# A change to a kernel

A Trainium2 kernel in Tile for eight cores. Each change is traced through the code before it is run; then its result is given, and at the end why.

## The reference

~~~python
import numpy as np
import jax
import jax.numpy as jnp
def _softmax(x, axis=-1):
    return jax.nn.softmax(x, axis=axis)
def _gelu(x):
    return jax.nn.gelu(x, approximate=True)
def _silu(x):
    return jax.nn.silu(x)
def _sigmoid(x):
    return jax.nn.sigmoid(x)
def _layernorm(x, axis=-1, eps=1e-05):
    m = jnp.mean(x, axis=axis, keepdims=True)
    v = jnp.var(x, axis=axis, keepdims=True)
    return (x - m) / jnp.sqrt(v + eps)
def _scatter_add(tgt, idx, src, axis=0):
    return tgt.at[idx].add(src)
def _segment_sum(src, seg, n):
    return jax.ops.segment_sum(src, seg, n)
kernel_name = 'mk_metaformer_d1_conv_nchw256_r4_142b62'
def setup_float32(seed: int=0):
    np.random.seed(seed)
    _w = jnp.asarray
    def _rec_inputs():
        import jax
        import jax.numpy as jnp
        _gk = jax.random.key(0)
        x = -0.0003929 + 0.9999 * jax.random.normal(jax.random.fold_in(_gk, 1), (16, 64, 32, 32), jnp.float32)
        return x
    x = _rec_inputs()
    def _L0_conv_setup():
        import jax, jax.numpy as jnp
        import numpy as np
        from jax import lax
        DN = ('NCHW', 'OHWI', 'NCHW')
        key = jax.random.key(0)
        k1, k2 = jax.random.split(key)
        N, C_IN, H, W, C_OUT, K = (16, 64, 32, 32, 64, 3)
        x = jax.random.normal(k1, (N, C_IN, H, W), dtype=jnp.float32)
        stdv = 1.0 / np.sqrt(C_IN * K * K)
        weight = jax.random.uniform(k2, (C_OUT, K, K, C_IN), dtype=jnp.float32, minval=-stdv, maxval=stdv)
        return {'x': x, 'weight': weight}
    _L0_conv_all = _L0_conv_setup()
    _L0_conv_in = {k: v for k, v in _L0_conv_all.items() if k in ('weight',)}
    del _L0_conv_all
    def _L0_ffn_setup():
        import math
        import jax, jax.numpy as jnp
        import numpy as np
        CAPACITY_FACTOR = 1.25
        TOP_K = 2
        LN_EPS = 1e-05
        def _layer_norm(x, gamma, beta):
            mu = jnp.mean(x, axis=-1, keepdims=True)
            var = jnp.var(x, axis=-1, keepdims=True)
            return (x - mu) * jax.lax.rsqrt(var + LN_EPS) * gamma + beta
        key = jax.random.key(0)
        ks = jax.random.split(key, 4)
        B, S, D, F, E = (8, 1024, 64, 128, 8)
        x = jax.random.normal(ks[0], (B, S, D), dtype=jnp.float32)
        Wr = jax.random.normal(ks[1], (D, E), dtype=jnp.float32) / np.sqrt(D)
        br = jnp.zeros((E,), jnp.float32)
        W1 = jax.random.normal(ks[2], (E, D, F), dtype=jnp.float32) / np.sqrt(D)
        b1 = jnp.zeros((E, F), jnp.float32)
        W2 = jax.random.normal(ks[3], (E, F, D), dtype=jnp.float32) / np.sqrt(F)
        b2 = jnp.zeros((E, D), jnp.float32)
        gamma = jnp.ones((D,), jnp.float32)
        beta = jnp.zeros((D,), jnp.float32)
        return {'x': x, 'Wr': Wr, 'br': br, 'W1': W1, 'b1': b1, 'W2': W2, 'b2': b2, 'gamma': gamma, 'beta': beta}
    _L0_ffn_all = _L0_ffn_setup()
    _L0_ffn_in = {k: v for k, v in _L0_ffn_all.items() if k in ('Wr', 'br', 'W1', 'b1', 'W2', 'b2', 'gamma', 'beta')}
    del _L0_ffn_all
    return {'x': x, 'L0_conv_weight': _L0_conv_in['weight'], 'L0_ffn_Wr': _L0_ffn_in['Wr'], 'L0_ffn_br': _L0_ffn_in['br'], 'L0_ffn_W1': _L0_ffn_in['W1'], 'L0_ffn_b1': _L0_ffn_in['b1'], 'L0_ffn_W2': _L0_ffn_in['W2'], 'L0_ffn_b2': _L0_ffn_in['b2'], 'L0_ffn_gamma': _L0_ffn_in['gamma'], 'L0_ffn_beta': _L0_ffn_in['beta']}
def reference_float32(x, L0_conv_weight, L0_ffn_Wr, L0_ffn_br, L0_ffn_W1, L0_ffn_b1, L0_ffn_W2, L0_ffn_b2, L0_ffn_gamma, L0_ffn_beta):
    import jax
    import jax.numpy as jnp
    def _L0_conv_ref(x, weight):
        import jax, jax.numpy as jnp
        import numpy as np
        from jax import lax
        DN = ('NCHW', 'OHWI', 'NCHW')
        xb = jnp.sign(x)
        wb = jnp.sign(weight)
        conv_sum = lax.conv_general_dilated(xb, wb, window_strides=(1, 1), padding=[(1, 1), (1, 1)], dimension_numbers=DN)
        xpad = jnp.pad(xb, ((0, 0), (0, 0), (0, 0), (1, 1)))
        xprod = xpad[..., :-2] * xpad[..., 1:-1] * xpad[..., 2:]
        wprod = jnp.prod(wb, axis=2)[:, :, None, :]
        conv_prod = lax.conv_general_dilated(xprod, wprod, window_strides=(1, 1), padding=[(1, 1), (0, 0)], dimension_numbers=DN)
        return 0.5 * (conv_sum - conv_prod)
    def _L0_ffn_ref(x, Wr, br, W1, b1, W2, b2, gamma, beta):
        import math
        import jax, jax.numpy as jnp
        import numpy as np
        CAPACITY_FACTOR = 1.25
        TOP_K = 2
        LN_EPS = 1e-05
        def _layer_norm(x, gamma, beta):
            mu = jnp.mean(x, axis=-1, keepdims=True)
            var = jnp.var(x, axis=-1, keepdims=True)
            return (x - mu) * jax.lax.rsqrt(var + LN_EPS) * gamma + beta
        B, S, D = x.shape
        E = Wr.shape[1]
        N = B * S
        K = TOP_K
        logits = jnp.mean(x, axis=1) @ Wr + br
        routing_weights = jax.nn.softmax(logits, axis=-1)
        capacity = float(math.ceil(N * CAPACITY_FACTOR / E))
        expected_loads = routing_weights.sum(axis=0) * (N / B)
        scale = jnp.where(expected_loads > capacity, capacity / expected_loads, 1.0)
        routing_weights = jax.nn.softmax(routing_weights * scale, axis=-1)
        rw_tok = jnp.broadcast_to(routing_weights[:, None, :], (B, S, E)).reshape(N, E)
        top_w, top_i = jax.lax.top_k(rw_tok, K)
        top_w = jax.nn.softmax(top_w, axis=-1)
        xf = x.reshape(N, D)
        h = jax.nn.gelu(jnp.einsum('nd,edf->enf', xf, W1) + b1[:, None, :], approximate=False)
        y = jnp.einsum('enf,efd->end', h, W2) + b2[:, None, :]
        w_dense = jnp.zeros((N, E), x.dtype).at[jnp.arange(N)[:, None], top_i].add(top_w)
        out = jnp.einsum('ne,end->nd', w_dense, y).reshape(B, S, D)
        out = _layer_norm(out + x, gamma, beta)
        return out
    def _gn(v, G=32, eps=1e-05):
        B_, C_, H_, W_ = v.shape
        g = v.reshape(B_, G, C_ // G, H_, W_)
        m = jnp.mean(g, axis=(2, 3, 4), keepdims=True)
        s = jnp.var(g, axis=(2, 3, 4), keepdims=True)
        return ((g - m) / jnp.sqrt(s + eps)).reshape(v.shape)
    def _ln_c(v, eps=1e-06):
        m = jnp.mean(v, axis=1, keepdims=True)
        s = jnp.var(v, axis=1, keepdims=True)
        return (v - m) / jnp.sqrt(s + eps)
    def _ln_t(v, eps=1e-05):
        m = jnp.mean(v, axis=-1, keepdims=True)
        s = jnp.var(v, axis=-1, keepdims=True)
        return (v - m) / jnp.sqrt(s + eps)
    def _to_tokens(v):
        B_, C_, H_, W_ = v.shape
        return v.reshape(B_, C_, H_ * W_).transpose(0, 2, 1)
    def _from_tokens(t, like):
        B_, C_, H_, W_ = like.shape
        return t.transpose(0, 2, 1).reshape(B_, C_, H_, W_)
    x = x + _L0_conv_ref(_ln_c(x), L0_conv_weight)
    t = _to_tokens(x)
    t = t + _L0_ffn_ref(_ln_t(t), L0_ffn_Wr, L0_ffn_br, L0_ffn_W1, L0_ffn_b1, L0_ffn_W2, L0_ffn_b2, L0_ffn_gamma, L0_ffn_beta)
    x = _from_tokens(t, x)
    return x
_drawn_inputs = setup_float32
def setup_float32(seed=0):
    import zlib
    import numpy as np
    out = dict(_drawn_inputs(seed))
    spreads = {'L0_ffn_br': (0.0, 0.1),
     'L0_ffn_b1': (0.0, 0.8),
     'L0_ffn_b2': (0.0, 0.8),
     'L0_ffn_gamma': (1.0, 0.6),
     'L0_ffn_beta': (0.0, 0.8)}
    factors = {'L0_ffn_Wr': 8.0}
    for name, (base, spread) in spreads.items():
        noise = np.random.default_rng([zlib.crc32(name.encode()), seed]).standard_normal(out[name].shape)
        drawn = base * np.exp(spread * noise) if base else spread * noise
        out[name] = jnp.asarray(drawn.astype(out[name].dtype))
    for name, factor in factors.items():
        out[name] = (out[name] * factor).astype(out[name].dtype)
    return out
def setup_inputs():
    return {k: jnp.asarray(v).astype(jnp.bfloat16) for k, v in setup_float32(0).items()}
def reference(**inputs):
    out = reference_float32(**{k: v.astype(jnp.float32) for k, v in inputs.items()})
    return jax.tree.map(lambda v: v.astype(jnp.bfloat16), out)
~~~

## The kernel

This version passes the check below.

~~~python
import concourse.bass as bass
import concourse.tile as tile
from concourse import mybir
from concourse.libnrt import PhysicalAddress, get_dma_mask_from_physical, logical_to_physical_core_id
F32 = mybir.dt.float32
BF = mybir.dt.bfloat16
I32 = mybir.dt.int32
U32 = mybir.dt.uint32
ACT = mybir.ActivationFunctionType
ALU = mybir.AluOpType
AX = mybir.AxisListType
ET = mybir.EngineType
GROUPS = [list(range(8))]
WARM = (19, 2, 3, 3, 4)
PIECES = [(0, 0, 256), (0, 256, 256), (1, 0, 256), (1, 256, 256)]
def input_shard_spec():
    return {"x": (("core_a", "core_b", "hbm"), None, None, None)}
def kernel(tc, ins, outs):
    nc = tc.nc
    out = outs[0]
    V, S, P, G = nc.vector, nc.scalar, nc.tensor, nc.gpsimd
    x_d = ins["x"][:, :, :, :].rearrange("n c h w -> (n c) (h w)")
    with tc.sbuf_pool(name="sb", bufs=1) as sb, tc.psum_pool(name="ps", bufs=1) as ps, tc.manual_schedule():
        uid = [0]
        def T(shape, dt, name):
            return sb.tile(shape, dt, name=name, tag=name)
        def PB(shape, dt, bank):
            uid[0] += 1
            return ps.tile(shape, dt, name=f"ps{uid[0]}", tag=f"ps{uid[0]}", offset=2048 * bank)
        half = lambda h: slice(64 * h, 64 * h + 64)
        xs = T([128, 1024], BF, "xs")
        wraw = T([64, 9, 64], BF, "wraw")
        w1z = [T([128, 8, 128], BF, f"w1z{h}") for h in range(2)]
        wr = T([128, 16], BF, "wr")
        gam = T([128, 1], BF, "gam")
        bet = T([1, 2, 64], BF, "bet")
        w2 = T([128, 8, 64], BF, "w2")
        b1r = T([8, 128], BF, "b1r")
        b2r = T([8, 64], BF, "b2r")
        brb = T([1, 2, 8], BF, "brb")
        rwall = T([8, 16], F32, "rwall")
        NP = len(PIECES)
        every = [T([128, 8, n], BF, f"every{k}") for k, (_, _, n) in enumerate(PIECES)]
        mine = [e[:, 0, :] for e in every]
        X0 = 17 * 32
        nc.scalar.dma_start(out=wraw[:], in_=ins["L0_conv_weight"][:, :, :, :].rearrange("o a b i -> o (a b) i"))
        nc.sync.dma_start(out=xs[:, 0:X0], in_=x_d[:, 0:X0])
        nc.sync.dma_start(out=xs[:, X0:1024], in_=x_d[:, X0:1024])
        S.preload_act_table_set("natural_log_exp_and_others")
        warm = T([128, 512], BF, "warm")
        V.memset(warm[:], 0.0)
        V.memset(wr[:], 0.0)
        for h in range(2):
            nc.sync.dma_start(out=wr[half(h), 8 * h:8 * h + 8], in_=ins["L0_ffn_Wr"][:, :])
        for h in range(2):
            nc.sync.dma_start(out=brb[:, h, :], in_=ins["L0_ffn_br"][:].unsqueeze(0))
        nc.sync.dma_start(out=w2[:], in_=ins["L0_ffn_W2"][:, :, :].rearrange("e f d -> f e d"))
        nc.sync.dma_start(out=b2r[:], in_=ins["L0_ffn_b2"][:, :])
        nc.sync.dma_start(out=b1r[:], in_=ins["L0_ffn_b1"][:, :])
        for h in range(2):
            nc.sync.dma_start(out=bet[:, h, :], in_=ins["L0_ffn_beta"][:].unsqueeze(0))
        for h in range(2):
            nc.sync.dma_start(out=w1z[h][half(h)], in_=ins["L0_ffn_W1"][:, :, :].rearrange("e d f -> d e f"))
        for h in range(2):
            nc.sync.dma_start(out=gam[half(h), :], in_=ins["L0_ffn_gamma"][:].unsqueeze(1))
        with tc.collective(replica_groups=GROUPS, shared_outs=[rwall[:], *[e[:] for e in every]], sems=1 + NP) as cc:
            ident = T([128, 128], BF, "ident")
            G.memset(ident[:], 0.0)
            G.affine_select(out=ident[:], in_=ident[:], compare_op=ALU.not_equal, fill=1.0, base=0,
                            pattern=[[-1, 128]], channel_multiplier=1)
            cneg = T([128, 128], BF, "cneg")
            V.memset(cneg[:], 0.0)
            for h in range(2):
                V.memset(cneg[half(h), half(h)], -1.0 / 64)
            bones = T([128, 2], BF, "bones")
            V.memset(bones[:], 0.0)
            for h in range(2):
                V.memset(bones[half(h), h:h + 1], 1.0 / 64)
            onesb = T([1, 512], BF, "onesb")
            V.memset(onesb[:], 1.0)
            onesf = T([1, 128], F32, "onesf")
            V.memset(onesf[:], 1.0)
            eps8 = T([1, 8], F32, "eps8")
            V.memset(eps8[:], 1e-5)
            capf = T([8, 128], F32, "capf")
            V.memset(capf[:], 1024.0 / 2560.0)
            cm = T([128, 128], BF, "cm")
            V.tensor_tensor(cm[:], cneg[:], ident[:], ALU.add)
            ci = T([64, 2, 2, 64], BF, "ci")
            for k in range(2):
                V.tensor_scalar(ci[:, k, 0], cm[:64, :64], 0.5 - k, None, ALU.mult)
                V.tensor_scalar(ci[:, k, 1], ident[:64, :64], 0.5 - k, None, ALU.mult)
            xb = T([128, 34, 34], BF, "xb")
            xp = T([128, 34, 32], BF, "xp")
            G.memset(xb[:, 0, :], 0.0)
            G.memset(xb[:, 33, :], 0.0)
            G.memset(xb[:, 1:33, 0:1], 0.0)
            G.memset(xb[:, 1:33, 33:34], 0.0)
            G.memset(xp[:, 0, :], 0.0)
            G.memset(xp[:, 33, :], 0.0)
            id38 = T([128, 128], BF, "id38")
            G.tensor_scalar(id38[:], ident[:], 0.375, None, ALU.mult)
            G.tensor_scalar(wr[:], wr[:], 1.0 / 1024, None, ALU.mult)
            for h in range(2):
                G.memset(w1z[h][half(1 - h)], 0.0)
            b2d = T([8, 2, 64], BF, "b2d")
            for h in range(2):
                G.tensor_copy(b2d[:, h, :], b2r[:])
            w2a = T([128, 8, 32], F32, "w2a")
            G.tensor_tensor(w2a[:], w2[:, :, 0:32], w2[:, :, 32:64], ALU.add)
            n = 16
            while n:
                G.tensor_tensor(w2a[:, :, 0:n], w2a[:, :, 0:n], w2a[:, :, n:2 * n], ALU.add)
                n //= 2
            w2m = T([128, 8], F32, "w2m")
            G.tensor_scalar(w2m[:], w2a[:, :, 0], 1.0 / 64, None, ALU.mult)
            w2c = T([128, 8, 64], BF, "w2c")
            G.tensor_tensor(w2c[:], w2[:], w2m[:].unsqueeze(2).broadcast_to([128, 8, 64]), ALU.subtract)
            gamf = T([128, 1], F32, "gamf")
            G.tensor_copy(gamf[:], gam[:])
            wm_ps = PB([128, 512], F32, 7)
            def busy(n, dst, cols=128):
                for _ in range(n):
                    P.matmul(dst[:, 0:cols], warm[:, 0:128], warm[:, 0:cols], start=True, stop=True)
            busy(WARM[0], wm_ps)
            sg = T([64, 12, 64], BF, "sg")
            gp = T([64, 9, 64], BF, "gp")
            sgv = sg[:, 0:9].rearrange("o (a b) i -> o a b i", a=3)
            p1 = T([128, 32, 32], BF, "p1")
            c_ps = [PB([128, 16, 32], F32, 4 + k) for k in range(2)]
            cv = [c[:].rearrange("p a b -> p (a b)") for c in c_ps]
            P.matmul(cv[0], cm[:], xs[:, 0:512], start=True, stop=True)
            P.matmul(cv[1][:, 0:32], cm[:], xs[:, 512:X0], start=True, stop=True)
            busy(WARM[1], wm_ps)
            P.matmul(cv[1][:, 32:512], cm[:], xs[:, X0:1024], start=True, stop=True)
            busy(WARM[2], wm_ps)
            S.activation(sg[:, 0:3], wraw[:, 0:3], ACT.Sign)
            V.tensor_scalar(gp[:, 3:9], wraw[:, 3:9], 0.0, None, ALU.is_gt)
            V.scalar_tensor_tensor(sg[:, 3:9], wraw[:, 3:9], 0.0, gp[:, 3:9], ALU.is_lt, ALU.subtract)
            S.activation(xb[:, 1:17, 1:33], c_ps[0][:], ACT.Sign)
            S.activation(xb[:, 17:18, 1:33], c_ps[1][:, 0:1, :], ACT.Sign)
            V.tensor_tensor(sg[:, 9:12], sgv[:, :, 0], sgv[:, :, 1], ALU.mult)
            V.tensor_tensor(sg[:, 9:12], sg[:, 9:12], sgv[:, :, 2], ALU.mult)
            wtc_ps = PB([128, 12, 64], F32, 0)
            wtr_ps = [PB([128, n, 64], F32, b) for n, b in ((8, 2), (4, 3))]
            wtc = T([128, 12, 64], BF, "wtc")
            wtr = T([128, 12, 64], BF, "wtr")
            def wtrans(dst, which, t):
                for f in range(2):
                    P.matmul(dst[half(f)], sg[:, t], ci[:, 1 if 3 <= t <= 9 else 0, which], start=True, stop=True)
            for t in range(12):
                wtrans(wtc_ps[:, t], 0, t)
            busy(WARM[3], wm_ps)
            V.tensor_copy(wtc[:, 0:4], wtc_ps[:, 0:4])
            S.activation(wtc[:, 4:8], wtc_ps[:, 4:8], ACT.Copy)
            S.activation(wtc[:, 8:12], wtc_ps[:, 8:12], ACT.Copy)
            S.activation(xb[:, 18:33, 1:33], c_ps[1][:, 1:16, :], ACT.Sign)
            for a, b in ((0, 17), (17, 32)):
                V.tensor_tensor(p1[:, a:b, :], xb[:, a + 1:b + 1, 0:32], xb[:, a + 1:b + 1, 2:34], ALU.mult)
                V.tensor_tensor(xp[:, a + 1:b + 1, :], p1[:, a:b, :], xb[:, a + 1:b + 1, 1:33], ALU.mult)
            def raw_weights():
                for t in range(12):
                    wtrans(wtr_ps[0][:, t] if t < 8 else wtr_ps[1][:, t - 8], 1, t)
                V.tensor_copy(wtr[:, 0:8], wtr_ps[0][:])
                S.activation(wtr[:, 8:12], wtr_ps[1][:], ACT.Copy)
            def conv(dst, w, center, q, taps):
                for t in taps:
                    for h in range(2):
                        for f in range(2):
                            r0 = 16 * q + 8 * f
                            if t == 0:
                                lhsT = center[half(h), half(h)]
                                rhs = xs[half(h), r0 * 32:r0 * 32 + 256].rearrange("p (a b) -> p a b", b=32)
                            elif t < 10:
                                kh, kw = divmod(t - 1, 3)
                                lhsT = w[half(h), t - 1, :]
                                rhs = xb[half(h), r0 + kh:r0 + kh + 8, kw:kw + 32]
                            else:
                                lhsT = w[half(h), t - 1, :]
                                rhs = xp[half(h), r0 + t - 10:r0 + t - 2, :]
                            P.matmul(dst[h][half(f)], lhsT, rhs, start=(t == 0 and w is wtc), stop=(t == 12), skip_group_check=True)
            c2_ps = [[PB([128, 8, 32], F32, (6 if q == 0 else 4) + h) for h in range(2)] for q in range(2)]
            x2_ps = [PB([128, 2, 8, 32], F32, h) for h in range(2)]
            x2v = [[x2_ps[h][:, q] for h in range(2)] for q in range(2)]
            sm = PB([128, 512], F32, 3)
            v2_ps = [sm[:, 8 * q:8 * q + 8] for q in range(2)]
            g_ps = [PB([128, 64], F32, 6)[:] for q in range(2)]
            lgt = PB([128, 24], F32, 7)
            lg_ps = lgt[:, 0:16]
            ld_ps = lgt[:, 16:24]
            b_ps = PB([128, 24], F32, 2)[:]
            c2b = T([128, 2, 512], BF, "c2b")
            sq2 = T([128, 2, 512], BF, "sq2")
            lv = T([128, 2, 8], F32, "lv")
            rr2 = T([128, 2, 8], BF, "rr2")
            gb = T([128, 2, 8, 8], BF, "gb")
            xt = T([128, 2, 512], BF, "xt")
            def variance(dst, blocks):
                P.matmul(dst[:, 0:2 * len(blocks)], onesf[:], eps8[:, 0:2 * len(blocks)], start=True, stop=False, skip_group_check=True)
                for j, b in enumerate(blocks):
                    P.matmul(dst[:, 2 * j:2 * j + 2], b, bones[:], start=False, stop=True, skip_group_check=True)
            def evac(q):
                src = [c2_ps[q][h][:].rearrange("p a b -> p (a b)") for h in range(2)]
                cs = slice(q * 256, q * 256 + 256)
                S.activation(sq2[:, 0, cs], src[0], ACT.Square)
                V.tensor_copy(c2b[:, 1, cs], src[1])
                V.tensor_copy(c2b[:, 0, cs], src[0])
                S.activation(sq2[:, 1, cs], src[1], ACT.Square)
            def stats(q):
                at = [(h, q * 256 + b * 128) for h in range(2) for b in range(2)]
                variance(v2_ps[q], [sq2[:, h, c:c + 128] for h, c in at])
                S.activation(lv[:, q], v2_ps[q], ACT.Ln)
                S.activation(rr2[:, q], lv[:, q], ACT.Exp, scale=-0.5)
                for j, (h, c) in enumerate(at):
                    P.matmul(g_ps[q][:, 16 * j:16 * j + 16], c2b[:, h, c:c + 128], wr[:], start=True, stop=True, skip_group_check=True)
                V.tensor_copy(gb[:, q].rearrange("p a b -> p (a b)"), g_ps[q])
            def logits(q):
                if q == 0:
                    P.matmul(lg_ps, onesb[:, 0:128], brb[:].rearrange("p a b -> p (a b)"), start=True, stop=False, skip_group_check=True)
                for j in range(8):
                    h = j // 4
                    P.matmul(lg_ps[:, 8 * h:8 * h + 8], rr2[:, q, j:j + 1].broadcast_to([128, 128]), gb[:, q, j, :],
                             start=False, stop=(q == 1 and j == 7), skip_group_check=True)
            b1T = T([128, 8], F32, "b1T")
            b2T = T([128, 8], BF, "b2T")
            b2c = T([128, 8], F32, "b2c")
            conv(c2_ps[0], wtc, cm, 0, range(13))
            raw_weights()
            evac(0)
            conv(c2_ps[1], wtc, cm, 1, range(8))
            P.matmul(b_ps[:, 0:8], b1r[:], ident[:8, :8], start=True, stop=True, skip_group_check=True)
            P.matmul(b_ps[:, 8:16], b2d[:].rearrange("e h d -> e (h d)"), ident[:8, :8], start=True, stop=True, skip_group_check=True)
            stats(0)
            S.activation(b1T[:], b_ps[:, 0:8], ACT.Copy)
            S.activation(b2T[:], b_ps[:, 8:16], ACT.Copy)
            conv(c2_ps[1], wtc, cm, 1, range(8, 13))
            evac(1)
            logits(0)
            P.matmul(b_ps[:, 16:24], cm[:], b2T[:], start=True, stop=True, skip_group_check=True)
            S.activation(b2c[:], b_ps[:, 16:24], ACT.Copy)
            for h in range(2):
                P.matmul(x2_ps[h][:].rearrange("p q a b -> p (q a b)"), bet[:].rearrange("a b c -> a (b c)"), onesb[:],
                         start=True, stop=False, skip_group_check=True)
            conv(x2v[0], wtr, ident, 0, range(2))
            stats(1)
            conv(x2v[0], wtr, ident, 0, range(2, 5))
            logits(1)
            m1 = T([128, 2], F32, "m1")
            V.tensor_reduce(m1[:], lg_ps.rearrange("p (a b) -> p a b", a=2), AX.X, ALU.max, negate=True)
            ee = T([128, 2, 8], F32, "ee")
            ss = T([128, 2], F32, "ss")
            for h in range(2):
                S.activation(ee[:, h], lg_ps[:, 8 * h:8 * h + 8], ACT.Exp, bias=m1[:, h:h + 1], accum_out=ss[:, h:h + 1])
            rs = T([128, 2], F32, "rs")
            V.reciprocal(rs[:], ss[:])
            rw = T([128, 2, 8], F32, "rw")
            V.tensor_tensor(rw[:], ee[:], rs[:].unsqueeze(2).broadcast_to([128, 2, 8]), ALU.mult)
            inc = cc.remote_dma_broadcast_einops(rwall[:], rw[0:1].rearrange("p a b -> p (a b)"), remote_sem=cc.sems[0],
                                                 repeat="R p f -> S (R p) f")
            def bcast(dst, r, cols, idn):
                for b, js in enumerate(cols):
                    for f in range(2):
                        P.matmul(dst[half(f), b * 128:(b + 1) * 128], r[:, js + f:js + f + 1].broadcast_to([128, 64]), idn[:],
                                 start=True, stop=True)
            rr2f = rr2[:].rearrange("p a b -> p (a b)")
            rb_ps = [PB([128, 512], F32, b) for b in (2, 6)]
            for h in range(2):
                bcast(rb_ps[h][:], rr2f, [4 * h, 4 * h + 2, 8 + 4 * h, 8 + 4 * h + 2], ident)
                V.tensor_tensor(xt[:, h], c2b[:, h], rb_ps[h][:], ALU.mult)
            conv(x2v[0], wtr, ident, 0, range(5, 13))
            conv(x2v[1], wtr, ident, 1, range(6))
            S.preload_act_table(ACT.Gelu)
            cc.wait_inc(cc.sems[0], inc, acquire=[rwall[:]])
            for h in range(2):
                P.matmul(ld_ps, capf[:], rwall[:, 8 * h:8 * h + 8], start=(h == 0), stop=(h == 1), skip_group_check=True)
            conv(x2v[1], wtr, ident, 1, range(6, 13))
            wm_ps = PB([128, 512], F32, 6)
            busy(WARM[4], wm_ps)
            rc = T([128, 8], F32, "rc")
            V.reciprocal(rc[:], ld_ps)
            z = T([128, 2, 8], F32, "z")
            V.scalar_tensor_tensor(z[:], rc[:].unsqueeze(1).broadcast_to([128, 2, 8]), 1.0, rw[:], ALU.min, ALU.mult)
            m8 = T([128, 2, 8], F32, "m8")
            ix = T([128, 2, 8], U32, "ix")
            regs = {}
            for h in range(2):
                V.max(m8[:, h], z[:, h])
            for h in range(2):
                V.max_index(ix[:, h], m8[:, h], z[:, h])
            d8 = T([128, 2, 8], F32, "d8")
            V.tensor_tensor(d8[:], m8[:], m8[:, :, 0:1].broadcast_to([128, 2, 8]), ALU.subtract)
            t8 = T([128, 2, 8], F32, "t8")
            S.activation(t8[:], d8[:], ACT.Tanh, scale=0.5)
            def load_regs(h, engine):
                _, vals = nc.values_load_multi_w_load_instructions(
                    ix[0:1, h, 0:2], engines={engine}, min_val=0, max_val=7,
                    skip_runtime_bounds_check_because="max_index over 8 values gives 0..7")
                regs[engine, h] = vals
            load_regs(0, ET.DVE)
            load_regs(1, ET.Pool)
            nt = T([128, 2, 8], F32, "nt")
            rn = T([128, 2, 8], F32, "rn")
            e8 = T([128, 2, 8], F32, "e8")
            s8 = T([128, 2], F32, "s8")
            q8 = T([128, 2], F32, "q8")
            dp = T([128, 2], F32, "dp")
            th = T([128, 2], F32, "th")
            tw = T([128, 2, 2], F32, "tw")
            w2s = T([128, 2, 2, 64], BF, "w2s")
            b2s = T([128, 2], F32, "b2s")
            b2t = T([128, 2], F32, "b2t")
            b2u = T([128, 2], F32, "b2u")
            hb = [[T([128, 2, n], BF, f"hb{k}_{s}") for s in range(2)] for k, (_, _, n) in enumerate(PIECES)]
            sq3 = [T([128, n], BF, f"sqc{k}") for k, (_, _, n) in enumerate(PIECES)]
            u = [T([128, n], BF, f"u{k}") for k, (_, _, n) in enumerate(PIECES)]
            ny = T([128, NP, 8], F32, "ny")
            na = T([128, NP, 8], F32, "na")
            nw = T([128, NP, 8], F32, "nw")
            r3 = T([128, NP, 8], BF, "r3")
            y_ps = [PB([128, n], F32, (2, 6)[k % 2]) for k, (_, _, n) in enumerate(PIECES)]
            v3 = [PB([128, 8], F32, 3)[:] for k in range(NP)]
            r_ps = [PB([128, n], F32, 7) for k, (_, _, n) in enumerate(PIECES)]
            h_ps = {}
            def mm1(k, s):
                h, c0, n = PIECES[k]
                h_ps[k, s] = PB([128, 2, 256], F32, (4, 5)[s])
                for f in range(2):
                    P.matmul(h_ps[k, s][:, f, 0:n], w1z[f][:, bass.ds(regs[ET.PE, h][s], 1), :].rearrange("p a f -> p (a f)"),
                             xt[:, h, c0:c0 + n], start=True, stop=True)
            def gelu(k, s):
                h, c0, n = PIECES[k]
                S.activation(hb[k][s][:], h_ps[k, s][:, :, 0:n], ACT.Gelu, bias=b1T[:, bass.ds(regs[ET.Activation, h][s], 1)])
            def mm2(k):
                h, c0, n = PIECES[k]
                P.matmul(y_ps[k][:], ident[:], xt[:, h, c0:c0 + n], start=True, stop=False, skip_group_check=True)
                for s in range(2):
                    for f in range(2):
                        P.matmul(y_ps[k][half(f), :], w2s[:, h, s, :], hb[k][s][:, f, :], start=False, stop=(s == 1), skip_group_check=True)
            def square(k):
                h, c0, n = PIECES[k]
                S.activation(sq3[k][:], y_ps[k][:], ACT.Square, bias=b2s[:, h:h + 1])
            def var3(k):
                variance(v3[k], [sq3[k][:, b:b + 128] for b in range(0, PIECES[k][2], 128)])
            def rstd(k):
                w = 2 * (PIECES[k][2] // 128)
                v, y, a, ww = v3[k][:, 0:w], ny[:, k, 0:w], na[:, k, 0:w], nw[:, k, 0:w]
                steps = [
                    lambda: V.tensor_scalar(y.bitcast(I32), v.bitcast(I32), -0.5, float(0x5F3759DF), ALU.mult, ALU.add),
                    lambda: V.tensor_tensor(a, y, y, ALU.mult),
                    lambda: V.tensor_tensor(ww, a, v, ALU.mult),
                    lambda: V.scalar_tensor_tensor(a, ww, -10.0 / 3, ww, ALU.add, ALU.mult),
                    lambda: V.scalar_tensor_tensor(r3[:, k, 0:w], a, 5.0, y, ALU.add, ALU.mult),
                ]
                def run(n):
                    for _ in range(n):
                        steps.pop(0)()
                return run
            def bc3(k):
                bcast(r_ps[k][:], r3[:, k], list(range(0, 2 * (PIECES[k][2] // 128), 2)), id38)
            def evac3(k):
                h, c0, n = PIECES[k]
                if k == NP - 1:
                    S.activation(u[k][:], y_ps[k][:], ACT.Identity, bias=b2g[:, h:h + 1], scale=gamf[:])
                else:
                    V.tensor_scalar(u[k][:], y_ps[k][:], b2s[:, h:h + 1], gamf[:], ALU.add, ALU.mult)
            def scale3(k):
                V.tensor_tensor(u[k][:], u[k][:], r_ps[k][:], ALU.mult)
            def add3(k):
                h, c0, n = PIECES[k]
                x2 = x2_ps[h][:].rearrange("p q a b -> p (q a b)")[:, c0:c0 + n]
                V.tensor_tensor(mine[k], u[k][:], x2, ALU.add)
            b2g = T([128, 2], F32, "b2g")
            def weights(h):
                E, et = (V, ET.DVE) if h == 0 else (G, ET.Pool)
                for i in range(2):
                    E.tensor_scalar(w2s[:, h, i, :], w2c[:, bass.ds(regs[et, h][i], 1), :].rearrange("p a d -> p (a d)"),
                                    tw[:, h, i:i + 1], None, ALU.mult)
                for i, dst in enumerate((b2t, b2u)):
                    E.tensor_tensor(dst[:, h:h + 1], b2c[:, bass.ds(regs[et, h][i], 1)], tw[:, h, i:i + 1], ALU.mult)
                E.tensor_tensor(b2s[:, h:h + 1], b2t[:, h:h + 1], b2u[:, h:h + 1], ALU.add)
                E.tensor_tensor(b2g[:, h:h + 1], b2s[:, h:h + 1], gamf[:], ALU.mult)
            V.tensor_scalar(nt[:], t8[:], -1.0, 1.0, ALU.mult, ALU.add)
            V.reciprocal(rn[:], nt[:])
            V.scalar_tensor_tensor(e8[:], t8[:], 1.0, rn[:], ALU.add, ALU.mult)
            V.tensor_reduce(s8[:], e8[:], AX.X, ALU.add)
            V.reciprocal(q8[:], s8[:])
            V.scalar_tensor_tensor(dp[:], e8[:, :, 1], -1.0, q8[:], ALU.add, ALU.mult)
            r = [rstd(k) for k in range(NP)]
            load_regs(0, ET.PE)
            load_regs(0, ET.Activation)
            mm1(0, 0)
            gelu(0, 0)
            S.activation(th[:], dp[:], ACT.Tanh, scale=0.5)
            mm1(0, 1)
            gelu(0, 1)
            V.tensor_scalar(tw[:, :, 0], th[:], -0.5, 0.5, ALU.mult, ALU.add)
            V.tensor_scalar(tw[:, :, 1], th[:], 0.5, 0.5, ALU.mult, ALU.add)
            load_regs(1, ET.PE)
            load_regs(1, ET.Activation)
            weights(0)
            weights(1)
            mm1(1, 0)
            gelu(1, 0)
            mm2(0)
            mm1(1, 1)
            square(0)
            gelu(1, 1)
            mm1(2, 0)
            gelu(2, 0)
            evac3(0)
            var3(0)
            r[0](5)
            mm1(2, 1)
            mm2(1)
            square(1)
            evac3(1)
            gelu(2, 1)
            mm1(3, 0)
            gelu(3, 0)
            bc3(0)
            mm1(3, 1)
            var3(1)
            r[1](1)
            scale3(0)
            r[1](1)
            add3(0)
            r[1](3)
            mm2(2)
            square(2)
            evac3(2)
            gelu(3, 1)
            bc3(1)
            var3(2)
            r[2](1)
            scale3(1)
            r[2](1)
            add3(1)
            r[2](3)
            mm2(3)
            square(3)
            evac3(3)
            var3(3)
            bc3(2)
            r[3](1)
            scale3(2)
            r[3](1)
            add3(2)
            r[3](3)
            bc3(3)
            scale3(3)
            add3(3)
            od = out[:, :, :, :].rearrange("(r n) c (q f h) w -> n q f c r (h w)", r=8, q=2, f=2)
            for arm in tc.SwitchCoreId([ET.Pool, ET.SP], n=512):
                rank = arm.logical % 8
                root = logical_to_physical_core_id(arm.logical - rank, arm.node_id_4, trn_type="TRN2")
                pa = PhysicalAddress.from_phys(root)
                me = arm.pa.phys
                if rank:
                    for k in range(NP):
                        cc.remote_dma(every[k][:, rank, :], mine[k], remote_sem=cc.sems[1 + k], pid=pa.pnc, routing_id=pa.rid,
                                      dma_engine_mask=get_dma_mask_from_physical(me, root))
                else:
                    srcs = [logical_to_physical_core_id(arm.logical + j, arm.node_id_4, trn_type="TRN2") for j in range(1, 8)]
                    inc = sum(bin(get_dma_mask_from_physical(q, me)).count("1") for q in srcs)
                    for k, (h, c0, n) in enumerate(PIECES):
                        cc.wait_inc(cc.sems[1 + k], inc, acquire=[every[k][:]])
                        for f in range(2):
                            nc.sync.dma_start(out=od[h, c0 // 256, f, :, :, 0:n], in_=every[k][half(f)])
~~~

## The check

Each version is built for the chip and then run in the instruction-level simulator with its race detector on. The run must end, and the outputs must be finite and agree with the reference within bounds. A version can fail by a data race, a semaphore race, a deadlock, NaN or inf, wrong values, a read of memory that it has not written, or a refusal by the build. The simulator fills memory that was never written with NaN and refuses most reads of bytes that still belong to an earlier tile. Tile gives a tile its slot at its first write; tiles of one tag take their slots in the order in which the code first writes them, while other ready work may be reordered; a deadlock over slots is found when the kernel is built. The race detector takes semaphore waits and drains, with what follows from them, as order. Queue order serves between TensorE's matmuls and transposes, except in the row-tile case below; on another engine it does not order a compute instruction's write after an earlier compute instruction's read, whatever the distance. It also counts as data races, when nothing orders them, two engines on one PSUM bank and 32-partition quadrant, reads included; two matmuls from different row tiles of one tiling mode into one bank and quadrant; and two Pool instructions in which different Q7 cores both read or both write the same 16 partitions, the cores being counted from each operand's start partition. A wait on an engine's compute instruction covers its earlier compute instructions. Most reads of SBUF or PSUM bytes last written under another tensor's name are refused, padding included.

## Change 1, to the kernel above

~~~diff
--- before.py
+++ after.py
@@ -11,7 +11,7 @@
 AX = mybir.AxisListType
 ET = mybir.EngineType
 GROUPS = [list(range(8))]
-WARM = (19, 2, 3, 3, 4)
+WARM = (19, 2, 3, 3)
 PIECES = [(0, 0, 256), (0, 256, 256), (1, 0, 256), (1, 256, 256)]
 def input_shard_spec():
     return {"x": (("core_a", "core_b", "hbm"), None, None, None)}
@@ -178,7 +178,7 @@
                             else:
                                 lhsT = w[half(h), t - 1, :]
                                 rhs = xp[half(h), r0 + t - 10:r0 + t - 2, :]
-                            P.matmul(dst[h][half(f)], lhsT, rhs, start=(t == 0 and w is wtc), stop=(t == 12), skip_group_check=True)
+                            P.matmul(dst[h][half(f)], lhsT, rhs, start=(t == 0), stop=(t == 12), skip_group_check=True)
             c2_ps = [[PB([128, 8, 32], F32, (6 if q == 0 else 4) + h) for h in range(2)] for q in range(2)]
             x2_ps = [PB([128, 2, 8, 32], F32, h) for h in range(2)]
             x2v = [[x2_ps[h][:, q] for h in range(2)] for q in range(2)]
@@ -206,6 +206,10 @@
                 V.tensor_copy(c2b[:, 1, cs], src[1])
                 V.tensor_copy(c2b[:, 0, cs], src[0])
                 S.activation(sq2[:, 1, cs], src[1], ACT.Square)
+            def add_beta(q):
+                for h in range(2):
+                    P.matmul(x2v[q][h].rearrange("p a b -> p (a b)"), bet[:].rearrange("a b c -> a (b c)"), onesb[:, 0:256],
+                             start=False, stop=True, skip_group_check=True)
             def stats(q):
                 at = [(h, q * 256 + b * 128) for h in range(2) for b in range(2)]
                 variance(v2_ps[q], [sq2[:, h, c:c + 128] for h, c in at])
@@ -238,12 +242,9 @@
             logits(0)
             P.matmul(b_ps[:, 16:24], cm[:], b2T[:], start=True, stop=True, skip_group_check=True)
             S.activation(b2c[:], b_ps[:, 16:24], ACT.Copy)
-            for h in range(2):
-                P.matmul(x2_ps[h][:].rearrange("p q a b -> p (q a b)"), bet[:].rearrange("a b c -> a (b c)"), onesb[:],
-                         start=True, stop=False, skip_group_check=True)
-            conv(x2v[0], wtr, ident, 0, range(2))
+            conv(x2v[0], wtr, ident, 0, range(4))
             stats(1)
-            conv(x2v[0], wtr, ident, 0, range(2, 5))
+            conv(x2v[0], wtr, ident, 0, range(4, 7))
             logits(1)
             m1 = T([128, 2], F32, "m1")
             V.tensor_reduce(m1[:], lg_ps.rearrange("p (a b) -> p a b", a=2), AX.X, ALU.max, negate=True)
@@ -267,15 +268,14 @@
             for h in range(2):
                 bcast(rb_ps[h][:], rr2f, [4 * h, 4 * h + 2, 8 + 4 * h, 8 + 4 * h + 2], ident)
                 V.tensor_tensor(xt[:, h], c2b[:, h], rb_ps[h][:], ALU.mult)
-            conv(x2v[0], wtr, ident, 0, range(5, 13))
-            conv(x2v[1], wtr, ident, 1, range(6))
+            conv(x2v[0], wtr, ident, 0, range(7, 13))
+            add_beta(0)
+            conv(x2v[1], wtr, ident, 1, range(2))
             S.preload_act_table(ACT.Gelu)
             cc.wait_inc(cc.sems[0], inc, acquire=[rwall[:]])
             for h in range(2):
                 P.matmul(ld_ps, capf[:], rwall[:, 8 * h:8 * h + 8], start=(h == 0), stop=(h == 1), skip_group_check=True)
-            conv(x2v[1], wtr, ident, 1, range(6, 13))
-            wm_ps = PB([128, 512], F32, 6)
-            busy(WARM[4], wm_ps)
+            conv(x2v[1], wtr, ident, 1, range(2, 9))
             rc = T([128, 8], F32, "rc")
             V.reciprocal(rc[:], ld_ps)
             z = T([128, 2, 8], F32, "z")
@@ -317,13 +317,13 @@
             na = T([128, NP, 8], F32, "na")
             nw = T([128, NP, 8], F32, "nw")
             r3 = T([128, NP, 8], BF, "r3")
-            y_ps = [PB([128, n], F32, (2, 6)[k % 2]) for k, (_, _, n) in enumerate(PIECES)]
+            y_ps = [PB([128, n], F32, 2) for k, (_, _, n) in enumerate(PIECES)]
             v3 = [PB([128, 8], F32, 3)[:] for k in range(NP)]
             r_ps = [PB([128, n], F32, 7) for k, (_, _, n) in enumerate(PIECES)]
             h_ps = {}
             def mm1(k, s):
                 h, c0, n = PIECES[k]
-                h_ps[k, s] = PB([128, 2, 256], F32, (4, 5)[s])
+                h_ps[k, s] = PB([128, 2, 256], F32, (4, 5, 6)[(2 * k + s) % 3])
                 for f in range(2):
                     P.matmul(h_ps[k, s][:, f, 0:n], w1z[f][:, bass.ds(regs[ET.PE, h][s], 1), :].rearrange("p a f -> p (a f)"),
                              xt[:, h, c0:c0 + n], start=True, stop=True)
@@ -401,16 +401,18 @@
             weights(1)
             mm1(1, 0)
             gelu(1, 0)
+            conv(x2v[1], wtr, ident, 1, range(9, 13))
+            add_beta(1)
+            mm1(1, 1)
             mm2(0)
-            mm1(1, 1)
             square(0)
             gelu(1, 1)
             mm1(2, 0)
             gelu(2, 0)
+            mm1(2, 1)
             evac3(0)
             var3(0)
             r[0](5)
-            mm1(2, 1)
             mm2(1)
             square(1)
             evac3(1)
~~~

### Trace

1. The hunks, in order.
 - `WARM` loses its fifth entry.
 - `conv` now starts with `start=(t == 0)` for `wtr` too; this touches `x2_ps` in banks 0 and 1.
 - New `add_beta(q)`: two matmuls of `bet` with `onesb[:, 0:256]` into `x2v[q][h]`, `start=False`.
 - The full-width beta matmuls with `start=True` go; x2 taps for q=0 become 0–3 and 4–6.
 - q=0 ends with 7–12 and `add_beta(0)`; q=1 gets taps 0–1.
 - q=1 gets 2–8 after the `ld_ps` matmuls; the second `wm_ps` (bank 6) and its `busy` go.
 - All `y_ps` sit in bank 2; `h_ps` rotates over banks 4, 5, 6.
 - q=1 taps 9–12 and `add_beta(1)` follow `gelu(1, 0)`; `mm1(1, 1)` precedes `mm2(0)`; `mm1(2, 1)` precedes `evac3(0)`.

2. `WARM`. The remaining uses are `busy(WARM[0], wm_ps)` through `busy(WARM[3], wm_ps)`, indices 0 to 3 of a four-tuple. The line with `WARM[4]` is removed with its tile. Nothing ever read that tile and no wait named it, so the removal leaves no dangling use.

3. Tap coverage. q=0 runs `range(4)`, `range(4, 7)`, `range(7, 13)`: 0 to 12, each once. q=1 runs `range(2)`, `range(2, 9)`, `range(9, 13)`: 0 to 12, each once. Beta goes in once per q. For q=1 the calls use `16*q + 8*f`, so rows begin at 16 and 24, as the c2 call does.

4. Does the new `start` destroy a sum? `x2_ps[h]` is [128, 2, 8, 32] fp32, 2·256·4 = 2048 bytes, exactly one bank: q=0 holds columns 0–255, q=1 columns 256–511.
 - q=0, t=0, h=0, f=0 starts in bank 0, partitions 0–63; f=1 starts in partitions 64–127. h=1 does the same in bank 1. Each pair of bank and half is started once, on separate quadrants, so f=1 does not clear f=0.
 - Taps 1–12 add where the bits are set.
 - q=1, t=0 starts in the same bank and quadrants and clears the bits of columns 0–255 as well. The Trainium skill (PSUM — Partial Sum Buffer) says that `first_mm` clears bits over the whole bank but not data, and that a later non-start matmul onto cleared columns would overwrite.
 Is there a later matmul into q=0's columns? `conv(x2v[0], wtr, ident, 0, range(7, 13))` and `add_beta(0)` both stand before `conv(x2v[1], wtr, ident, 1, range(2))` in TensorE's queue, and no call names `x2v[0]` afterwards. The same page has matmuls starting and completing in program order. The q=0 sums are final when their bits are cleared and stay readable.

5. Does `add_beta` add? `add_beta(0)` runs while q=0's bits are still set by taps 0–12 in all four quadrants, so it adds. `add_beta(1)` runs after q=1's t=0 set columns 256–511, and no start in banks 0 or 1 lies between: `mm1(0,·)` and `mm1(1,0)` start in banks 4, 5, 6, and the `ld_ps` matmuls start in bank 7. It adds. The `stop=True` at t=12 before it has no effect on the bits, and `skip_group_check=True` is set.

6. Operands of `add_beta`. lhsT is `bet` as [1, 128], rhs is [1, 256], output [128, 256] from the [128, 8, 32] view, contiguous inside one bank. `bet` is written by its two DMAs and `onesb` by the memset of all 512 columns. Partition order (f, c) matches `bet[:, h, :]` repeated twice and conv's `half(f)` output. The sum changes only in fp32 addition order.

7. Row tiles. In bank 1, conv h=1 uses weights from partitions 64–127 with 64 output columns, while `add_beta` uses one row at partition 0 with 128 columns. Could that count as two row tiles into one bank? The race rule applies to row tiles of one tiling mode; a 64-column conv and a 128-column beta matmul are not the same mode. Within conv, h=0 writes only bank 0 and h=1 only bank 1, and the two beta matmuls share row tile 0. No pair meets the rule.

8. First write of `x2_ps`. Banks 0 and 1 last held `wtc_ps` (3072 bytes), read by the three copies into `wtc`, all placed before conv on `c2_ps`. The first write is now the t=0 matmul with start, so no old bytes are accumulated. All 512 columns and all 128 partitions get written before `add3(0)`, whose code comes after `add_beta(1)`. Tile makes its read wait for the last same-bank write.

9. `y_ps` in bank 2. The trips are: `mm2(0)`, `square(0)`, `evac3(0)`, then `mm2(1)`, `square(1)`, `evac3(1)`, then `mm2(2)`, `square(2)`, `evac3(2)`, then `mm2(3)`, `square(3)`, `evac3(3)`. Is `y_ps[k]` read after `mm2(k+1)`? `scale3` and `add3` read `u`, `r_ps` and `x2_ps` only. Each tile is finished before the next takes the bank. The earlier occupant `rb_ps[0]` ends at the product into `xt[:, 0]`.

10. `h_ps` rotation, `(2*k + s) % 3`: (0,0)→4, (0,1)→5, (1,0)→6, (1,1)→4, (2,0)→5, (2,1)→6, (3,0)→4, (3,1)→5. Reuses: (1,1) follows `gelu(0, 0)`; (2,0) follows `gelu(0, 1)`; (2,1) follows `gelu(1, 0)`; (3,0) follows `gelu(1, 1)`; (3,1) follows `gelu(2, 0)`. Every previous reader is earlier in the code. Bank 6 previously held `rb_ps[1]`, whose last reader makes `xt[:, 1]`; moving `y_ps[1]` and `y_ps[3]` out leaves bank 6 to `h_ps` alone from then on.

11. Can the new order form a cycle?
 - TensorE: `mm1(1,0)`, conv 9–12, `add_beta(1)`, `mm1(1,1)`, `mm2(0)`, `mm1(2,0)`, `mm1(2,1)`, `var3(0)`, `mm2(1)`.
 - ScalarE: `gelu(1,0)`, `square(0)`, `gelu(1,1)`, `gelu(2,0)`, `square(1)`.
 - `mm2(0)` needs `gelu(0,0)`, `gelu(0,1)` and `weights(0)`, none waiting on later TensorE work. `square(0)` needs `mm2(0)`; `gelu(1,1)` needs `mm1(1,1)`, already issued.
 - `mm1(2,1)` needs `gelu(1,0)`. `mm2(1)` needs `gelu(1,1)` and `evac3(0)`, and `evac3(0)` needs `mm2(0)`.
 - PE registers for h=1 are loaded before `mm1(2, 0)`.
 All edges point backwards in program order.

12. Exchange and neighbours. `cc.wait_inc(cc.sems[0], ...)` and its increment are unaltered; conv 2–8 merely follows the `ld_ps` matmuls. `lgt` stays alive in bank 7 until `V.reciprocal(rc[:], ld_ps)`, and `r_ps[0]` first writes there at `bc3(0)`, much later. Bank 3 keeps its order: `r[k]` is exhausted before `var3(k+1)`.

13. The riskiest access is q=1's start in a bank that already holds q=0's sum. It is closed by `add_beta(0)` standing directly before `conv(x2v[1], wtr, ident, 1, range(2))`, together with the clearing of bits only. The second is the single bank for four `y_ps` tiles, closed by `evac3(k)` preceding `mm2(k+1)`. No fault remains; the forecast is that the version passes.

Verdict before the run: it passes the check (chance of passing: 92 in 100).

### Result

The version passed the check.

## Why change 1 passed

A near version gave wrong values:

~~~text
AssertionError: relative error 6.575680e-01 > 2e-2
assert 0.657567954049399 < 0.02
~~~

From that version to this one:

~~~diff
--- before.py
+++ after.py
@@ -207,4 +207,8 @@
                 V.tensor_copy(c2b[:, 0, cs], src[0])
                 S.activation(sq2[:, 1, cs], src[1], ACT.Square)
+            def add_beta(q):
+                for h in range(2):
+                    P.matmul(x2v[q][h].rearrange("p a b -> p (a b)"), bet[:].rearrange("a b c -> a (b c)"), onesb[:, 0:256],
+                             start=False, stop=True, skip_group_check=True)
             def stats(q):
                 at = [(h, q * 256 + b * 128) for h in range(2) for b in range(2)]
@@ -266,4 +270,5 @@
                 V.tensor_tensor(xt[:, h], c2b[:, h], rb_ps[h][:], ALU.mult)
             conv(x2v[0], wtr, ident, 0, range(7, 13))
+            add_beta(0)
             conv(x2v[1], wtr, ident, 1, range(2))
             S.preload_act_table(ACT.Gelu)
@@ -398,4 +403,5 @@
             gelu(1, 0)
             conv(x2v[1], wtr, ident, 1, range(9, 13))
+            add_beta(1)
             mm1(1, 1)
             mm2(0)
@@ -405,7 +411,4 @@
             gelu(2, 0)
             mm1(2, 1)
-            for h in range(2):
-                P.matmul(x2_ps[h][:].rearrange("p q a b -> p (q a b)"), bet[:].rearrange("a b c -> a (b c)"), onesb[:],
-                         start=False, stop=True, skip_group_check=True)
             evac3(0)
             var3(0)
~~~

Each `x2_ps[h]` fills one 2 KiB bank: q=0 in columns 0–255, q=1 in columns 256–511. With `start=(t == 0)`, the q=1 tap 0 clears the written-bits of the whole bank on its quadrants, q=0's columns included. The Trainium skill (PSUM — Partial Sum Buffer) states the rule: the clear takes bits, not data, over the bank, and a later matmul without the flag overwrites where the bit is clear.

The place that could break is therefore any accumulation into q=0 after q=1 has started. The line that keeps it right is `add_beta(0)` directly before `conv(x2v[1], wtr, ident, 1, range(2))`: q=0's sum is complete before its bits go. `add_beta(1)` comes after q=1's tap 0 has set its own columns, so it adds.

The near version added beta over all 512 columns, with `start=False`, after `mm1(2, 1)`. By then q=0's bits were clear and q=1's set, so in columns 0–255 beta replaced the residual and convolution sum, while q=1 was right. That fits its message: finite values, relative error 6.575680e-01 against 2e-2. The code and that rule decide the cause; the message gives only the error.

On a chip. No chip run of this version is shown, and a pass in the simulator leaves that open.

The trace in hindsight. The forecast was right. Step 4 decided it, with step 5 for beta: it found that q=1's tap 0 clears q=0's bits and that nothing accumulates into q=0 afterwards.



Step 7 rested on a guess in part: that the 64-column conv and the 128-column beta matmul count as different tiling modes. The clean run shows only that the checker reports no race there, not that the modes are the reason.

To carry over. When two accumulation groups share a PSUM bank and quadrants and each has its own start, check that every matmul into the first group, late bias terms included, is issued before the second group's start.
